# Completion wait of the GpSimd gather stream in the shared edge block: how much of a group must land before the next group is issued

A Trainium2 kernel in raw Bass, reviewed for correctness before it was run.

## The reference

~~~python
import numpy as np
import jax
import jax.numpy as jnp
def _softmax(x, axis=-1):
    return jax.nn.softmax(x, axis=axis)
def _gelu(x):
    return jax.nn.gelu(x, approximate=True)
def _silu(x):
    return jax.nn.silu(x)
def _sigmoid(x):
    return jax.nn.sigmoid(x)
def _layernorm(x, axis=-1, eps=1e-05):
    m = jnp.mean(x, axis=axis, keepdims=True)
    v = jnp.var(x, axis=axis, keepdims=True)
    return (x - m) / jnp.sqrt(v + eps)
def _scatter_add(tgt, idx, src, axis=0):
    return tgt.at[idx].add(src)
def _segment_sum(src, seg, n):
    return jax.ops.segment_sum(src, seg, n)
kernel_name = 'mk_gnn_resnorm_d2_gnn_r8_6b9563'
def setup_inputs(seed: int=0):
    np.random.seed(seed)
    _w = jnp.asarray
    def _rec_inputs():
        import jax
        import jax.numpy as jnp
        _gk = jax.random.key(seed)
        x = -0.0001006 + 1 * jax.random.normal(jax.random.fold_in(_gk, 1), (6250, 96), jnp.float32)
        _s = jax.random.randint(jax.random.fold_in(_gk, 2), (100000,), 0, 6250, jnp.int32)
        _d = jax.random.randint(jax.random.fold_in(_gk, 3), (100000,), 0, 6250, jnp.int32)
        _loop = jnp.arange(6250, dtype=jnp.int32)
        src = jnp.concatenate([_s, _d, _loop])
        dst = jnp.concatenate([_d, _s, _loop])
        _o = jnp.argsort(dst, stable=True)
        src = src[_o]
        dst = dst[_o]
        edge_attr_4 = 0.000714719 + 1.00021 * jax.random.normal(jax.random.fold_in(_gk, 11), (206250, 4), jnp.float32)
        return (x, src, dst, edge_attr_4)
    x, src, dst, edge_attr_4 = _rec_inputs()
    def _L0_gnn_setup():
        import jax, jax.numpy as jnp
        import numpy as np
        EPS = 1e-05
        def _mlp(h, W, b, gamma, beta):
            h = jax.nn.relu(h @ W + b)
            mu = jnp.mean(h, axis=0)
            var = jnp.mean(jnp.square(h - mu), axis=0)
            return gamma * (h - mu) * jax.lax.rsqrt(var + EPS) + beta
        key = jax.random.key(seed)
        ks = jax.random.split(key, 10)
        N, E, C_in, C_out, E_dim = (6250, 100000, 96, 96, 4)
        x = jax.random.normal(ks[0], (N, C_in), dtype=jnp.float32)
        edge_index = jax.random.randint(ks[1], (2, E), 0, N, dtype=jnp.int64)
        edge_attr = jax.random.normal(ks[2], (E, E_dim), dtype=jnp.float32)
        s = lambda fan_in: 1.0 / np.sqrt(fan_in)
        W_node = jax.random.uniform(ks[3], (C_in, C_out), jnp.float32, -s(C_in), s(C_in))
        b_node = jnp.zeros((C_out,), jnp.float32)
        g_node = jnp.ones((C_out,), jnp.float32)
        beta_node = jnp.zeros((C_out,), jnp.float32)
        W_edge = jax.random.uniform(ks[4], (E_dim, C_out), jnp.float32, -s(E_dim), s(E_dim))
        b_edge = jnp.zeros((C_out,), jnp.float32)
        g_edge = jnp.ones((C_out,), jnp.float32)
        beta_edge = jnp.zeros((C_out,), jnp.float32)
        M_in = 2 * C_in + C_out
        W_msg = jax.random.uniform(ks[5], (M_in, C_out), jnp.float32, -s(M_in), s(M_in))
        b_msg = jnp.zeros((C_out,), jnp.float32)
        g_msg = jnp.ones((C_out,), jnp.float32)
        beta_msg = jnp.zeros((C_out,), jnp.float32)
        return dict(x=x, edge_index=edge_index, edge_attr=edge_attr, W_node=W_node, b_node=b_node, g_node=g_node, beta_node=beta_node, W_edge=W_edge, b_edge=b_edge, g_edge=g_edge, beta_edge=beta_edge, W_msg=W_msg, b_msg=b_msg, g_msg=g_msg, beta_msg=beta_msg)
    _L0_gnn_all = _L0_gnn_setup()
    _L0_gnn_in = {k: v for k, v in _L0_gnn_all.items() if k in ('W_node', 'b_node', 'g_node', 'beta_node', 'W_edge', 'b_edge', 'g_edge', 'beta_edge', 'W_msg', 'b_msg', 'g_msg', 'beta_msg')}
    del _L0_gnn_all
    def _L1_gnn_setup():
        import jax, jax.numpy as jnp
        import numpy as np
        N_NODES = 6250
        N_EDGES = 100000
        DIM = 96
        HEADS = 4
        LAYERS = 3
        NEG_SLOPE = 0.2
        def _gat_layer(x, src, dst, W, a_src, a_dst, b):
            N = x.shape[0]
            H, C = a_src.shape
            h = (x @ W).reshape(N, H, C)
            alpha_s = jnp.einsum('nhc,hc->nh', h, a_src)
            alpha_d = jnp.einsum('nhc,hc->nh', h, a_dst)
            e = jax.nn.leaky_relu(alpha_s[src] + alpha_d[dst], NEG_SLOPE)
            m = jax.ops.segment_max(e, dst, num_segments=N)
            m = jnp.where(jnp.isfinite(m), m, 0.0)
            ex = jnp.exp(e - m[dst])
            den = jax.ops.segment_sum(ex, dst, num_segments=N)
            alpha = ex / (den[dst] + 1e-16)
            msg = h[src] * alpha[:, :, None]
            out = jax.ops.segment_sum(msg, dst, num_segments=N)
            return out.reshape(N, H * C) + b
        key = jax.random.key(seed)
        ks = jax.random.split(key, 6)
        C = DIM // HEADS
        x = jax.random.normal(ks[0], (N_NODES, DIM), dtype=jnp.float32)
        edge_index = jax.random.randint(ks[1], (2, N_EDGES), 0, N_NODES, dtype=jnp.int32)
        W = jax.random.normal(ks[2], (LAYERS, DIM, DIM), dtype=jnp.float32) * (1.0 / np.sqrt(DIM))
        att_src = jax.random.normal(ks[3], (LAYERS, HEADS, C), dtype=jnp.float32) * (1.0 / np.sqrt(C))
        att_dst = jax.random.normal(ks[4], (LAYERS, HEADS, C), dtype=jnp.float32) * (1.0 / np.sqrt(C))
        bias = jnp.zeros((LAYERS, DIM), dtype=jnp.float32)
        return {'x': x, 'edge_index': edge_index, 'W': W, 'att_src': att_src, 'att_dst': att_dst, 'bias': bias}
    _L1_gnn_all = _L1_gnn_setup()
    _L1_gnn_in = {k: v for k, v in _L1_gnn_all.items() if k in ('W', 'att_src', 'att_dst', 'bias')}
    del _L1_gnn_all
    return {'x': x, 'src': src, 'dst': dst, 'edge_attr_4': edge_attr_4, 'L0_gnn_W_node': _L0_gnn_in['W_node'], 'L0_gnn_b_node': _L0_gnn_in['b_node'], 'L0_gnn_g_node': _L0_gnn_in['g_node'], 'L0_gnn_beta_node': _L0_gnn_in['beta_node'], 'L0_gnn_W_edge': _L0_gnn_in['W_edge'], 'L0_gnn_b_edge': _L0_gnn_in['b_edge'], 'L0_gnn_g_edge': _L0_gnn_in['g_edge'], 'L0_gnn_beta_edge': _L0_gnn_in['beta_edge'], 'L0_gnn_W_msg': _L0_gnn_in['W_msg'], 'L0_gnn_b_msg': _L0_gnn_in['b_msg'], 'L0_gnn_g_msg': _L0_gnn_in['g_msg'], 'L0_gnn_beta_msg': _L0_gnn_in['beta_msg'], 'L1_gnn_W': _L1_gnn_in['W'], 'L1_gnn_att_src': _L1_gnn_in['att_src'], 'L1_gnn_att_dst': _L1_gnn_in['att_dst'], 'L1_gnn_bias': _L1_gnn_in['bias']}
def reference(x, src, dst, edge_attr_4, L0_gnn_W_node, L0_gnn_b_node, L0_gnn_g_node, L0_gnn_beta_node, L0_gnn_W_edge, L0_gnn_b_edge, L0_gnn_g_edge, L0_gnn_beta_edge, L0_gnn_W_msg, L0_gnn_b_msg, L0_gnn_g_msg, L0_gnn_beta_msg, L1_gnn_W, L1_gnn_att_src, L1_gnn_att_dst, L1_gnn_bias):
    import jax
    import jax.numpy as jnp
    def _L0_gnn_ref(x, edge_index, edge_attr, W_node, b_node, g_node, beta_node, W_edge, b_edge, g_edge, beta_edge, W_msg, b_msg, g_msg, beta_msg):
        import jax, jax.numpy as jnp
        import numpy as np
        EPS = 1e-05
        def _mlp(h, W, b, gamma, beta):
            h = jax.nn.relu(h @ W + b)
            mu = jnp.mean(h, axis=0)
            var = jnp.mean(jnp.square(h - mu), axis=0)
            return gamma * (h - mu) * jax.lax.rsqrt(var + EPS) + beta
        node_feat = _mlp(x, W_node, b_node, g_node, beta_node)
        edge_feat = _mlp(edge_attr, W_edge, b_edge, g_edge, beta_edge)
        row, col = (edge_index[0], edge_index[1])
        message = jnp.concatenate([x[row], x[col], edge_feat], axis=1)
        message = _mlp(message, W_msg, b_msg, g_msg, beta_msg)
        agg = jax.ops.segment_sum(message, col, num_segments=node_feat.shape[0])
        return agg + node_feat
    def _L1_gnn_ref(x, edge_index, W, att_src, att_dst, bias):
        import jax, jax.numpy as jnp
        import numpy as np
        N_NODES = 6250
        N_EDGES = 100000
        DIM = 96
        HEADS = 4
        LAYERS = 3
        NEG_SLOPE = 0.2
        def _gat_layer(x, src, dst, W, a_src, a_dst, b):
            N = x.shape[0]
            H, C = a_src.shape
            h = (x @ W).reshape(N, H, C)
            alpha_s = jnp.einsum('nhc,hc->nh', h, a_src)
            alpha_d = jnp.einsum('nhc,hc->nh', h, a_dst)
            e = jax.nn.leaky_relu(alpha_s[src] + alpha_d[dst], NEG_SLOPE)
            m = jax.ops.segment_max(e, dst, num_segments=N)
            m = jnp.where(jnp.isfinite(m), m, 0.0)
            ex = jnp.exp(e - m[dst])
            den = jax.ops.segment_sum(ex, dst, num_segments=N)
            alpha = ex / (den[dst] + 1e-16)
            msg = h[src] * alpha[:, :, None]
            out = jax.ops.segment_sum(msg, dst, num_segments=N)
            return out.reshape(N, H * C) + b
        src = edge_index[0]
        dst = edge_index[1]
        for l in range(W.shape[0]):
            x = jax.nn.relu(_gat_layer(x, src, dst, W[l], att_src[l], att_dst[l], bias[l]))
        return x
    edge_index = jnp.stack([src, dst])
    x = _layernorm(x + _L0_gnn_ref(x, edge_index, edge_attr_4, L0_gnn_W_node, L0_gnn_b_node, L0_gnn_g_node, L0_gnn_beta_node, L0_gnn_W_edge, L0_gnn_b_edge, L0_gnn_g_edge, L0_gnn_beta_edge, L0_gnn_W_msg, L0_gnn_b_msg, L0_gnn_g_msg, L0_gnn_beta_msg), axis=-1)
    x = _layernorm(x + _L1_gnn_ref(x, edge_index, L1_gnn_W, L1_gnn_att_src, L1_gnn_att_dst, L1_gnn_bias), axis=-1)
    return x
_drawn_inputs = setup_inputs
def setup_inputs(seed=0):
    import zlib
    import numpy as np
    out = dict(_drawn_inputs(seed))
    spreads = {'L0_gnn_b_node': (0.0, 0.8),
     'L0_gnn_g_node': (1.0, 0.6),
     'L0_gnn_beta_node': (0.0, 0.8),
     'L0_gnn_b_edge': (0.0, 0.1),
     'L0_gnn_g_edge': (1.0, 0.2),
     'L0_gnn_beta_edge': (0.0, 0.389),
     'L0_gnn_b_msg': (0.0, 0.1),
     'L0_gnn_g_msg': (1.0, 0.2),
     'L0_gnn_beta_msg': (0.0, 0.1),
     'L1_gnn_bias': (0.0, 0.1)}
    factors = {'L1_gnn_att_dst': 8.0}
    for name, (base, spread) in spreads.items():
        noise = np.random.default_rng([zlib.crc32(name.encode()), seed]).standard_normal(out[name].shape)
        drawn = base * np.exp(spread * noise) if base else spread * noise
        out[name] = jnp.asarray(drawn.astype(out[name].dtype))
    for name, factor in factors.items():
        out[name] = (out[name] * factor).astype(out[name].dtype)
    return out
~~~

## The kernel before

This version passed the check below.

Parts that the change does not touch are left out, as marked.

~~~python
from contextlib import ExitStack
import concourse.bass as bass
from concourse import mybir
ALU = mybir.AluOpType
ACT = mybir.ActivationFunctionType
AX = mybir.AxisListType
F32 = mybir.dt.float32
I32 = mybir.dt.int32
BF16 = mybir.dt.bfloat16
P = 128
N, E, D, DE = 6250, 206250, 96, 4
LAYERS, H = 3, 4
C = D // H
EPS = 1e-5
SLOPE = 0.2
GAIN = 1 / SLOPE - 1
TPG = 7
GE = P * TPG
NG = -(-E // GE)
EPAD = NG * GE
NT = -(-N // P)
NPAD = NT * P
RING = 8
ERING = RING
CHUNK = 8
NC = -(-NG // CHUNK)
IW = CHUNK * TPG
LAG = 4
WA = 32
NWA = NPAD // WA
SPARE_A = 2
SPARE_M = 2
TW = D + 1 + H
ZW = WA - 1 + P
MW = D + 1
ROW_A = D + 4
ROW_B = D
TBW = WA + 4
PARTS = [(0, 0), (1, 0), (2, 0), (0, 1), (1, 1), (0, 2)]
KE = len(PARTS) * DE
QUADS_A = [[("row", -4), ("row", -3), ("row", -2), ("row", -1)],
# ... lines 42 to 46 left out
QUADS_M = [[("ready", 0), ("ready", 1), ("window", 0), ("window", 1)],
# ... lines 48 to 51 left out
LISTW = 64
AT_A, AT_M = 0, 4 * len(QUADS_A)
TOP = 2 * (NWA + SPARE_A) * ROW_A
BACK, STEPS_AT = 4, 6
PAIRS = NG * NWA // 2 + 2
LIST = -(-PAIRS // P) * P
CH = 512
FULL = E // CH
SPAN = 8
SURE = 4
KG = -(-NG // P)
MASKED = -1e30
FLOOR = 1e20
PENALTY = 3e30
PADDED = 1e9
def gnn_kernel(nc, x, xT, src, dst, edgeT, Wn, bn, gn, betan, We, be, ge, betae,
               Wm, bm, gm, betam, Wl, WlT, att_src, att_dst, bias, out):
    with ExitStack() as ctx:
        def sb(name, shape, dt=F32):
            return ctx.enter_context(nc.sbuf_tensor(name, shape, dt))
        def dram(name, shape, dt=F32):
            return nc.dram_tensor(name, shape, dt).ap()
        names = []
        def sem(name):
            names.append(name)
            return ctx.enter_context(nc.semaphore(name))
# ... lines 78 to 96 left out
        idx = sb("idx", [P, 2, IW], I32)
        rows = sb("rows", [P, RING, TPG, TW])
        XT = sb("XT", [D + 1, NPAD])
        xn = sb("xn", [P, NT, D])
# ... lines 101 to 113 left out
        ps = ctx.enter_context(nc.psum_tensor("ps", [P, 8, 512], F32))
# ... lines 115 to 125 left out
 cols=sb("cols", [D, 8]),
            We6=sb("sWe6", [KE, D]), We_b=sb("sWe_b", [KE, D], BF16),
            WT=sb("sWT", [D, LAYERS, D]), att=sb("att", [D, LAYERS, 2 * H]),
# ... lines 129 to 131 left out
        LOADS = 13 + 2 * H
# ... lines 133 to 143 left out
        LOADED = 16 * (12 + 6 + 2 + 1 + 2 * H + len(PARTS))
        SEG = EPAD * DE // P
# ... lines 146 to 256 left out
        FIELDS = ("q", "group", "base", "ready", "slot", "eslot", "row", "table", "window", "parts", "tile", "within")
        of = {f: work[:, 5120 + 8 * k:5120 + 8 * k + STEPS_AT] for k, f in enumerate(FIELDS)}
        INTS = ("group", "ring", "base", "window", "table", "tile", "within")
# ... lines 260 to 333 left out
        with nc.Block() as block:
            @block.vector
            def _(dve):
# ... lines 337 to 341 left out
                with dve.Fori(0, chunks) as c:
# ... lines 343 to 348 left out
                    OPS = 15
# ... lines 350 to 358 left out
                    link(dve.tensor_copy(int_of["base"], of["base"]))
                    dve.tensor_scalar(int_of["ring"], int_of["group"], RING - 1, None, ALU.bitwise_and)
                    dve.tensor_scalar(int_of["window"], int_of["base"], 5, None, ALU.arith_shift_right)
                    dve.tensor_scalar(int_of["table"], int_of["base"], WA - 1, None, ALU.bitwise_and)
# ... lines 363 to 394 left out
        STACK_AT = (NT + SPARE_M) * MW
        EDGES_AT = STACK_AT + (NWA + SPARE_A) * ROW_B // 2
# ... lines 397 to 413 left out
        TB = 4
        NB = -(-NT // TB)
# ... lines 416 to 439 left out
                dve.memset(lift[:], 0.0)
                dve.wait_ge(s_w, 1)
                got_w = ps[0:D, 6, 0:LAYERS * 2 * H].rearrange("p (l k h) -> p l k h", l=LAYERS, k=2)
                dve.tensor_copy(w_all[0:D, :, D + 1:TW], got_w[:, :, 0, :])
                dve.tensor_copy(z_all[:, :, WA - 1:ZW:WA], got_w[:, :, 1, :])
                for k in range(2):
                    for b, ts in enumerate(tiles):
                        dve.wait_ge(s_t1, k * NB + b + 1)
                        to = stage_m if k == 0 else b_rows
                        dve.tensor_copy(to[:, ts[0]:ts[-1] + 1, :],
                                        ps[:, (k * NB + b) % 2, 0:len(ts) * D].rearrange("p (t c) -> p t c", c=D)).then_inc(s_t2, 1)
                dve.wait_ge(s_t2, 2 * NB)
                split(dve, s_bsplit, b_rows, b_part)
            @block.sync
            def _(sp):
                sp.wait_ge(s_t2, NB)
                sp.dma_start(table_m.rearrange("(t p) c -> p t c", p=P), stage_m).then_inc(s_tab, 16)
                for k in range(3):
                    sp.wait_ge(s_bsplit, 1 + 2 * k)
                    sp.dma_start(b_dram[k].rearrange("(t p) c -> p t c", p=P), b_part[k]).then_inc(s_sent_b, 16)
            @block.scalar
            def _(act):
                for b in range(NB):
                    n = min(512, NPAD - b * 512)
                    act.wait_ge(s_n, b + 1)
                    nc.scalar.activation(nfT[:, b * 512:b * 512 + n], bank(2 + b % 4, D, n), ACT.Relu,
                                         bias=cols[:, 0:1]).then_inc(s_nf, 1)
        TAIL = E - FULL * CH
        MACRO = FULL // SPAN
        REST = FULL - MACRO * SPAN
        e_in = work[0:KE, 0:SPAN * CH].bitcast(BF16).rearrange("p (b n) -> p b n", b=2)
        relu_u = work[0:D, 4704:4704 + 4 * CH].rearrange("p (b n) -> p b n", b=4)
        estat = big[0:D, 0:(FULL + 1) * 6].rearrange("p (n s) -> p n s", s=6)
        s_ein = [sem(f"s_ein{b}") for b in range(2)]
        s_u = sem("s_u")
        s_ru = sem("s_ru")
        s_st = sem("s_st")
        s_ew = sem("s_ew")
        s_sq = sem("s_sq")
        with nc.Block() as block:
            @block.sync
            def _(sp):
                sp.wait_ge(s_parts, 16 * len(PARTS))
                sp.wait_ge(s_sent_b, 16 * 3)
                for k in range(3):
                    sp.dma_start(b_stack[k * WA:(k + 1) * WA, 0:NWA, :], b_dram[k].rearrange("(w n) c -> n w c", n=WA)).then_inc(s_stack, 16)
                for b in range(2):
                    sp.dma_start(e_in[:, b, :], edge_parts[:, b * SPAN * CH:(b + 1) * SPAN * CH]).then_inc(s_ein[b], 16)
                with sp.Fori(1, MACRO // 2) as i:
                    for b in range(2):
                        sp.wait_ge(s_u, 2 * SPAN * i - SPAN + SPAN * b)
                        sp.dma_start(e_in[:, b, :],
                                     edge_parts[:, bass.ds(i * (2 * SPAN * CH) + b * SPAN * CH, SPAN * CH)]).then_inc(s_ein[b], 16)
                sp.wait_ge(s_u, MACRO * SPAN)
                rest = E - MACRO * SPAN * CH
                sp.dma_start(e_in[:, 0, 0:rest], edge_parts[:, MACRO * SPAN * CH:E]).then_inc(s_ein[0], 16)
                sp.wait_ge(s_stack, 16 * 3)
                sp.wait_ge(s_tab, 16)
            @block.tensor
            def _(pe):
                def chunk(b, j, k, n=CH):
                    pe.matmul(bank(k % 4, D, n), wt["We_b"][:], e_in[:, b, j * CH:j * CH + n],
                              start=True, stop=True).then_inc(s_u, 1)
                for b in range(2):
                    pe.wait_ge(s_ein[b], 16)
                    for j in range(SPAN):
                        k = b * SPAN + j
                        if k >= 4:
                            pe.wait_ge(s_ru, k - 3)
                        chunk(b, j, k)
                with pe.Fori(1, MACRO // 2) as i:
                    for b in range(2):
                        pe.wait_ge(s_ein[b], 16 * i + 16)
                        for j in range(SPAN):
                            pe.wait_ge(s_ru, 2 * SPAN * i + (b * SPAN + j - 3))
                            chunk(b, j, j)
                pe.wait_ge(s_ein[0], 16 * (MACRO // 2) + 16)
                for j in range(REST + 1):
                    k = MACRO * SPAN + j
                    pe.wait_ge(s_ru, k - 3)
                    chunk(0, j, k, CH if j < REST else TAIL)
                pe.wait_ge(s_ew, 7)
                pe.matmul(ps[0:D + 1, 7, 0:D], lift[:], wt["W3"][:], start=True, stop=True).then_inc(s_c1, 1)
            @block.scalar
            def _(act):
                def chunk(k, n=CH):
                    nc.scalar.activation(relu_u[:, k % 4, 0:n], bank(k % 4, D, n), ACT.Relu,
                                         bias=cols[:, 3:4]).then_inc(s_ru, 1)
                act.preload_act_table(ACT.Exp)
                for k in range(8):
                    act.wait_ge(s_u, k + 1)
                    if k >= 4:
                        act.wait_ge(s_st, k - 3)
                    chunk(k)
                with act.Fori(1, FULL // 8) as i:
                    for j in range(8):
                        act.wait_ge(s_u, 8 * i + j + 1)
                        act.wait_ge(s_st, 8 * i + (j - 3))
                        chunk(j)
                for k in range(FULL // 8 * 8, FULL + 1):
                    act.wait_ge(s_u, k + 1)
                    act.wait_ge(s_st, k - 3)
                    chunk(k, CH if k < FULL else TAIL)
                act.wait_ge(s_ew, 3)
                nc.scalar.activation(small[0:D, 32:34], small[0:D, 34:36], ACT.Sqrt).then_inc(s_sq, 1)
            @block.vector
            def _(dve):
                with dve.Fori(0, FULL // 4) as i:
                    for j in range(4):
                        dve.wait_ge(s_ru, 4 * i + j + 1)
                        dve.bn_stats(estat[:, bass.ds(4 * i + j, 1), :].rearrange("p n s -> p (n s)"), relu_u[:, j, :]).then_inc(s_st, 1)
                for k in range(FULL // 4 * 4, FULL + 1):
                    dve.wait_ge(s_ru, k + 1)
                    n = CH if k < FULL else TAIL
                    dve.bn_stats(estat[:, k, :], relu_u[:, k % 4, 0:n]).then_inc(s_st, 1)
                dve.wait_ge(s_st, FULL + 1)
                dve.bn_aggr(small[0:D, 36:38], estat.rearrange("p n s -> p (n s)")).then_inc(s_ew, 1)
                dve.wait_ge(s_ew, 1)
                dve.tensor_scalar(small[0:D, 34:36], small[0:D, 36:38], EPS, None, ALU.add).then_inc(s_ew, 2)
                dve.wait_ge(s_sq, 1)
                dve.reciprocal(small[0:D, 38:39], small[0:D, 33:34]).then_inc(s_ew, 1)
                dve.wait_ge(s_ew, 4)
                dve.tensor_tensor(small[0:D, 39:40], small[0:D, 38:39], cols[:, 4:5], ALU.mult).then_inc(s_ew, 1)
                dve.wait_ge(s_ew, 5)
                dve.tensor_scalar(W3s[0:D, :], wt["W3"][:], small[0:D, 39:40], None, ALU.mult)
                dve.tensor_tensor(small[0:D, 40:41], small[0:D, 36:37], small[0:D, 39:40], ALU.mult).then_inc(s_ew, 1)
                dve.wait_ge(s_ew, 6)
                dve.tensor_tensor(lift[:, D:D + 1], cols[:, 5:6], small[0:D, 40:41], ALU.subtract).then_inc(s_ew, 1)
                dve.wait_ge(s_c1, 1)
                dve.tensor_tensor(W3s[D:D + 1, :], ps[D:D + 1, 7, 0:D], rowsb[D:D + 1, 0, :], ALU.add)
        def wait_positive(eng, counted, value, register):
            eng.reg_alu(register, value, 0, ALU.max)
            eng.wait_ge(counted, register)
        sp_wanted, dve_wanted, pe_wanted = (e.alloc_register(f"wanted{k}") for k, e in enumerate((nc.sync, nc.vector, nc.tensor)))
        def edge_block(quads, at_quads, table, width, with_edges, emit, passes):
            s_idx = [emit.sems[f"idx{k}"] for k in range(2)]
            s_gat = [emit.sems[f"gat{k}"] for k in range(RING)]
            s_edge = [emit.sems[f"edge{k}"] for k in range(RING)]
            landed, begun, settled, done, freed = (emit.sems[n] for n in ("landed", "begun", "settled", "done", "freed"))
            with nc.Block() as block:
                @block.sync
                def _(sp):
                    def load_indices(c, b):
                        sp.dma_start(idx[:, b, :], src[:, bass.ds(c * IW, IW)]).then_inc(s_idx[b], 16)
                    def load_edges(g, k):
                        sp.dma_start(edge_ring[:, k * GE:(k + 1) * GE], edge_parts[:, bass.ds(g * GE, GE)]).then_inc(s_edge[k], 16)
                    def hand_over(k, turn):
                        sp.wait_ge(s_gat[k], before[len(range(k, NG, RING))] + turn * (16 * TPG) + 16 * TPG)
                        if with_edges:
                            sp.wait_ge(s_edge[k], turn * 16 + 16)
                        sp.sem_inc(landed, TPG)
                    def release(g, k):
                        _, (end,) = nc.values_load_multi_w_load_instructions(
                            ends[0:1, bass.ds(g, 1)], engines=[sp.engine], min_val=1, max_val=NG * (NWA + 1),
                            skip_runtime_bounds_check_because="every group has one step or more, and no more than the windows")
                        wait_positive(sp, done, end, sp_wanted)
                        sp.sem_inc(freed, 1)
                        if with_edges:
                            load_edges(g + ERING, k)
                    before = {n: passes * (16 * TPG * n) if isinstance(passes, int) else sp.snap(passes * (16 * TPG * n))
                              for n in {len(range(k, NG, RING)) for k in range(RING)}}
                    for c in range(2):
                        load_indices(c, c)
                    if with_edges:
                        for g in range(ERING):
                            load_edges(g, g)
                    for g in range(LAG):
                        hand_over(g, 0)
                    SPAN_G = 2 * CHUNK
                    LOOPS = (NG - LAG - RING) // SPAN_G
                    with sp.Fori(0, LOOPS) as i:
                        for u in range(SPAN_G):
                            k = LAG + u
                            hand_over(k % RING, 2 * i + k // RING)
                            if k % CHUNK == CHUNK - 1:
                                load_indices(2 * i + k // CHUNK + 2, k // CHUNK % 2)
                            release(i * SPAN_G + u, u % RING)
                    for g in range(LAG + LOOPS * SPAN_G, NG):
                        hand_over(g % RING, g // RING)
                        if g % CHUNK == CHUNK - 1 and g // CHUNK + 2 < NC:
                            load_indices(g // CHUNK + 2, g // CHUNK % 2)
                        if g - LAG + RING < NG:
                            release(g - LAG, (g - LAG) % RING)
                @block.gpsimd
                def _(pool):
                    gone = {n: passes * (16 * TPG * n) if isinstance(passes, int) else pool.snap(passes * (16 * TPG * n))
                            for n in {len(range(k, NG, RING)) for k in range(RING)}}
                    def settle(k, turn, n):
                        pool.wait_ge(s_gat[k], gone[len(range(k, NG, RING))] + turn * (16 * TPG) + 16 * n)
                        pool.sem_inc(settled, 1)
                    def gather(g, k, c):
                        if k % CHUNK == 0:
                            pool.wait_ge(s_idx[k // CHUNK], c * 16 + 16)
                        if not (isinstance(g, int) and g < RING):
                            pool.wait_ge(freed, g - (RING - 1))
                        pool.sem_inc(begun, 1)
                        for j in range(TPG):
                            at = k % CHUNK * TPG + j
                            pool.indirect_dma_start(rows[:, k % RING, j, 0:width], None, table,
                                                    bass.IndirectOffsetOnAxis(ap=idx[:, k // CHUNK, at:at + 1], axis=0)).then_inc(s_gat[k % RING], 16)
                        settle(k % RING, 2 * c + k // RING, TPG)
                    for g in range(2 * CHUNK):
                        gather(g, g, 0)
                    with pool.Fori(1, NG // (2 * CHUNK)) as i:
                        for k in range(2 * CHUNK):
                            gather(i * (2 * CHUNK) + k, k, i)
                    for g in range(NG // (2 * CHUNK) * 2 * CHUNK, NG):
                        gather(g, g % (2 * CHUNK), g // (2 * CHUNK))
                def take_pairs(eng, wanted, step):
                    most = PAIRS - 2
                    pairs = SURE + eng.value_load(ctl[0:1, 0:1], min_val=NG // 2 - SURE, max_val=most - SURE)
                    bounds = dict(row=(0, NWA * ROW_A), ready=(TPG, NG * TPG), window=(0, NWA), table=(0, (WA - 1) * TBW),
                                  slot=(0, (RING - 1) * TPG * TW), eslot=(0, (ERING - 1) * GE), parts=(0, NWA * ROW_B),
                                  tile=(0, NT * MW), within=(0, 2 * (P - 1)))
                    def pair(i, parities, live):
                        told = {}
                        if wanted:
                            k0, k1 = wanted[0], wanted[-1] + 1
                            _, values = nc.values_load_multi_w_load_instructions(
                                steps[bass.ds(i, 1), at_quads + 4 * k0:at_quads + 4 * k1], engines=[eng.engine], min_val=0, max_val=TOP,
                                skip_runtime_bounds_check_because="the list is made of steps within these bounds")
                            told |= {e: nc.s_assert_within(v, *bounds[e[0]], skip_runtime_bounds_check_because=
                                                           "the list is made of steps within these bounds")
                                     for e, v in zip(sum(quads[k0:k1], []), values) if e}
                        for par in parities:
                            step(2 * i + par, par, lambda lag: live(par, lag), lambda f, lag: told[f, par - lag])
                    pair(0, (0, 1), lambda par, lag: lag <= par)
                    pair(1, (0, 1), lambda par, lag: lag <= 2 + par)
                    with eng.Fori(2, pairs) as i:
                        pair(i, (0, 1), lambda par, lag: True)
                    pair(pairs, (0, 1), lambda par, lag: lag > par)
                    pair(pairs + 1, (0, 1), lambda par, lag: lag > 2 + par)
                @block.vector
                def _(dve):
                    take_pairs(dve, emit.vector_quads, emit.vector(dve))
                @block.scalar
                def _(act):
                    act.preload_act_table(ACT.Exp)
                    take_pairs(act, emit.scalar_quads, emit.scalar(act))
                @block.tensor
                def _(pe):
                    take_pairs(pe, emit.tensor_quads, emit.tensor(pe))
        shared = {f"{n}{k}": sem(f"{n}{k}") for n in ("gat", "edge") for k in range(RING)}
        shared |= {n: sem(n) for n in ("idx0", "idx1", "landed", "begun", "settled", "done", "freed")}
        cleared = [v for n, v in shared.items() if not n.startswith("gat")]
        step_sems = {n: sem(n) for n in (
            "eq_ready", "low_ready", "win_ready", "eqt_ready", "eqts_ready", "u_ready", "ut_ready", "pre_ready", "v_ready",
            "rr_ready", "s_ready", "inside_ready", "squares_ready", "squares_added")}
        edge_ring = big[0:KE, EDGES_AT:EDGES_AT + ERING * GE // 2].bitcast(BF16)
        eq = work[:, 0:2 * GE].rearrange("p (s j n) -> p s j n", s=2, j=TPG)
        eqT = work[0:3 * WA, 1792:1792 + GE].bitcast(BF16).rearrange("p (s j n) -> p s j n", s=2, j=TPG)
        uT = work[0:D + 1, 2688:2688 + 2 * GE].rearrange("p (s e) -> p s e", s=2)
        vsum = work[:, 4480:4480 + TPG * D].rearrange("p (j c) -> p j c", j=TPG)
        rr = work[:, 5152:5152 + 2 * TPG * MW].rearrange("p (s j c) -> p s j c", s=2, j=TPG)
        squares = work[:, 6510:6510 + TPG * D].rearrange("p (j c) -> p j c", j=TPG)
        square_sums = work[:, 7182:7182 + TPG * D].rearrange("p (j c) -> p j c", j=TPG)
        b_win = work[0:3 * WA, 7854:7854 + D].bitcast(BF16).rearrange("p (s c) -> p s c", s=2)
        b_low = work[0:3 * WA, 7950:7950 + D // 2].bitcast(BF16)
        inside = small[:, 24:24 + 2 * TPG].rearrange("p (s j) -> p s j", s=2)
        selects = select[:].rearrange("p b k -> p (b k)")
        withins = within[:].rearrange("p c k -> p (c k)")
        HALVES = [(0, 4), (4, TPG)]
        def rows_of(slot):
            return rows[:].rearrange("p r j c -> p (r j c)")[:, bass.ds(slot, TPG * TW)].rearrange("p (j c) -> p j c", c=TW)
        class Message:
            sems = shared
            vector_quads, scalar_quads, tensor_quads = (0, 1, 2, 3), (), (4,)
            @staticmethod
            def vector(dve):
                s = step_sems
                def accumulate(k, par, at):
                    dve.wait_ge(s["s_ready"], k + 1)
                    if not (isinstance(k, int) and k == 0):
                        dve.wait_ge(shared["done"], k)
                    low = big[:, bass.ds(at("tile", 2), MW)]
                    high = big[:, bass.ds(at("tile", 2) + MW, MW)]
                    dve.scalar_tensor_tensor(low, ps[:, 6 + par, 0:MW], withins[:, bass.ds(at("within", 2), 1)], low, ALU.mult, ALU.add)
                    dve.scalar_tensor_tensor(high, ps[:, 6 + par, 0:MW], withins[:, bass.ds(at("within", 2) + 1, 1)], high,
                                             ALU.mult, ALU.add).then_inc(shared["done"], 1)
                def add_squares(k, par, at):
                    dve.wait_ge(s["squares_ready"], k + 1)
                    if not (isinstance(k, int) and k == 0):
                        dve.wait_ge(s["squares_added"], k)
                    dve.tensor_tensor(square_sums, square_sums, squares, ALU.add).then_inc(s["squares_added"], 1)
                def match(q, par, at):
                    wait_positive(dve, shared["landed"], at("ready", 0), dve_wanted)
                    d = dstf[:, bass.ds(at("ready", 0), TPG)]
                    for h in range(H):
                        last = dve.scalar_tensor_tensor(
                            eq[:, par, :, h * WA:(h + 1) * WA], d.unsqueeze(2).broadcast_to([P, TPG, WA]),
                            base_w[:, bass.ds(at("window", 0), 1)],
                            selects[:, bass.ds(at("table", 0), WA)].unsqueeze(1).broadcast_to([P, TPG, WA]),
                            ALU.subtract, ALU.is_equal)
                    last.then_inc(s["eq_ready"], 1)
                    if not (isinstance(q, int) and q == 0):
                        dve.wait_ge(s["win_ready"], q)
                    dve.tensor_scalar(b_low, b_all[:, bass.ds(at("parts", 0) + ROW_B, D)],
                                      selects[0:3 * WA, bass.ds(at("table", 0) + WA + 1, 1)], None, ALU.mult).then_inc(s["low_ready"], 1)
                    dve.wait_ge(s["eq_ready"], q + 1)
                    dve.tensor_reduce(inside[:, par], eq[:, par, :, 0:WA], AX.X, ALU.add).then_inc(s["inside_ready"], 1)
                    dve.wait_ge(s["low_ready"], q + 1)
                    dve.scalar_tensor_tensor(b_win[:, par], b_all[:, bass.ds(at("parts", 0), D)],
                                             selects[0:3 * WA, bass.ds(at("table", 0) + WA, 1)], b_low,
                                             ALU.mult, ALU.add).then_inc(s["win_ready"], 1)
                def add_source(k, par, at):
                    if not (isinstance(k, int) and k == 0):
                        dve.wait_ge(s["rr_ready"], k)
                    for half, (j0, j1) in enumerate(HALVES):
                        dve.wait_ge(s["pre_ready"], 2 * k + half + 1)
                        ins = dve.tensor_tensor(
                            vsum[:, j0:j1, :],
                            ps[:, 4 + half, 0:(j1 - j0) * D].rearrange("p (j c) -> p j c", c=D),
                            rows_of(at("slot", 1))[:, j0:j1, 0:D], ALU.add)
                    ins.then_inc(s["v_ready"], 1)
                    dve.wait_ge(s["v_ready"], k + 1)
                    dve.wait_ge(s["inside_ready"], k + 1)
                    if not (isinstance(k, int) and k < 2):
                        dve.wait_ge(s["squares_ready"], k - 1)
                    dve.scalar_tensor_tensor(rr[:, par, :, 0:D], vsum, 0.0, inside[:, par].unsqueeze(2).broadcast_to([P, TPG, D]),
                                             ALU.max, ALU.mult).then_inc(s["rr_ready"], 1)
                def step(q, par, live, at):
                    if live(2):
                        accumulate(q - 2, (par - 2) % 2, at)
                    if live(0):
                        match(q, par, at)
                    if live(2):
                        add_squares(q - 2, (par - 2) % 2, at)
                    if live(1):
                        add_source(q - 1, (par - 1) % 2, at)
                return step
            @staticmethod
            def scalar(act):
                s = step_sems
                def copy_match(q, par, at):
                    act.wait_ge(s["eqt_ready"], q + 1)
                    if not (isinstance(q, int) and q < 2):
                        act.wait_ge(s["pre_ready"], 2 * q - 2)
                    nc.scalar.activation(eqT[:, par].rearrange("p j n -> p (j n)"),
                                         ps[0:3 * WA, 0:2, :].rearrange("p b n -> p (b n)")[:, 0:GE], ACT.Copy).then_inc(s["eqts_ready"], 1)
                def edge_relu(q, par, at):
                    act.wait_ge(s["u_ready"], q + 1)
                    if not (isinstance(q, int) and q < 2):
                        act.wait_ge(s["pre_ready"], 2 * q - 2)
                    nc.scalar.activation(uT[0:D, par].rearrange("p (b n) -> p b n", b=2), ps[0:D, 2:4, 0:GE // 2], ACT.Relu,
                                         bias=cols[:, 3:4]).then_inc(s["ut_ready"], 1)
                def square(k, par, at):
                    act.wait_ge(s["rr_ready"], k + 1)
                    if not (isinstance(k, int) and k == 0):
                        act.wait_ge(s["squares_added"], k)
                    nc.scalar.activation(squares, rr[:, par, :, 0:D], ACT.Square).then_inc(s["squares_ready"], 1)
                def step(q, par, live, at):
                    if live(0):
                        edge_relu(q, par, at)
                    if live(0):
                        copy_match(q, par, at)
                    if live(1):
                        square(q - 1, (par - 1) % 2, at)
                return step
            @staticmethod
            def tensor(pe):
                s = step_sems
                def turn_match(q, par, at):
                    pe.wait_ge(s["eq_ready"], q + 1)
                    if not (isinstance(q, int) and q == 0):
                        pe.wait_ge(s["eqts_ready"], q)
                    for j in range(TPG):
                        last = pe.transpose(ps[0:3 * WA, j // 4, (j % 4) * P:(j % 4 + 1) * P],
                                            eq[:, par, j, 0:3 * WA], ident[:])
                    last.then_inc(s["eqt_ready"], 1)
                def edge_product(q, par, at):
                    wait_positive(pe, shared["landed"], at("ready", 0), pe_wanted)
                    if not (isinstance(q, int) and q == 0):
                        pe.wait_ge(s["ut_ready"], q)
                    for half in range(2):
                        last = pe.matmul(bank(2 + half, D, GE // 2), wt["We_b"][:],
                                         edge_ring[:, bass.ds(at("eslot", 0) + half * (GE // 2), GE // 2)],
                                         start=True, stop=True)
                    last.then_inc(s["u_ready"], 1)
                def message_product(k, par, at):
                    pe.wait_ge(s["eqts_ready"], k + 1)
                    pe.wait_ge(s["ut_ready"], k + 1)
                    pe.wait_ge(s["win_ready"], k + 1)
                    if not (isinstance(k, int) and k == 0):
                        pe.wait_ge(s["v_ready"], k)
                    ut = uT[:, par].rearrange("p (e j) -> p j e", j=TPG)
                    for half, (j0, j1) in enumerate(HALVES):
                        for j in range(j0, j1):
                            o = ps[:, 4 + half, (j - j0) * D:(j - j0 + 1) * D]
                            pe.matmul(o, ut[:, j, :], W3s[:], start=True, stop=False)
                            last = pe.matmul(o, eqT[:, par, j, :], b_win[:, par], start=False, stop=True)
                        last.then_inc(s["pre_ready"], 1)
                def node_sums(k, par, at):
                    pe.wait_ge(s["rr_ready"], k + 1)
                    if not (isinstance(k, int) and k < 2):
                        pe.wait_ge(shared["done"], k - 1)
                    for j in range(TPG):
                        last = pe.matmul(ps[:, 6 + par, 0:MW], eq[:, par, j, :], rr[:, par, j, :], start=(j == 0), stop=(j == TPG - 1))
                    last.then_inc(s["s_ready"], 1)
                def step(q, par, live, at):
                    if live(2):
                        node_sums(q - 2, (par - 2) % 2, at)
# ... lines 841 to 961 left out
        NEGMAX, BASE, LOGIT = D + 1, D + 2, D + 3
# ... lines 963 to 1134 left out
        WPB = 512 // WA
        WB = -(-NWA // WPB)
# ... lines 1137 to 1266 left out
_RENAME = dict(
# ... lines 1268 to 1271 left out
_ORDER = ["x", "xT", "src", "dst", "edgeT", "Wn", "bn", "gn", "betan", "We", "be", "ge", "betae",
          "Wm", "bm", "gm", "betam", "Wl", "WlT", "att_src", "att_dst", "bias"]
def kernel(**inputs):
# ... lines 1275 to 1291 left out
    for name in _ORDER:
        a = _np.ascontiguousarray(given[name])
        arrays[f"in_{name}_dram"] = a
        args.append(nc.dram_tensor(f"in_{name}_dram", a.shape, _mybir.dt.from_np(a.dtype), kind="ExternalInput").ap())
    args.append(nc.dram_tensor("out_0_dram", (N, D), _mybir.dt.float32, kind="ExternalOutput").ap())
# ... lines 1297 to 1300 left out
~~~

## The change

The edge block gathers source rows for 231 groups of 896 edges. GpSimd issues seven indirect DMAs per group into an eight-slot ring, and each slot has its own completion semaphore. The change lets GpSimd go on to the next group's gathers while the last gather of the current group is still in flight, so that descriptor generation overlaps the tail of the transfer. The sync engine still waits for the full group in `hand_over` before it tells the consumers that the rows have landed.

~~~diff
--- before.py
+++ after.py
@@ -636,9 +636,9 @@
                         for j in range(TPG):
                             at = k % CHUNK * TPG + j
                             pool.indirect_dma_start(rows[:, k % RING, j, 0:width], None, table,
                                                     bass.IndirectOffsetOnAxis(ap=idx[:, k // CHUNK, at:at + 1], axis=0)).then_inc(s_gat[k % RING], 16)
-                        settle(k % RING, 2 * c + k // RING, TPG)
+                        settle(k % RING, 2 * c + k // RING, TPG - 1)
                     for g in range(2 * CHUNK):
                         gather(g, g, 0)
                     with pool.Fori(1, NG // (2 * CHUNK)) as i:
                         for k in range(2 * CHUNK):
~~~

## The check

The check is the build for the chip, then a run in the instruction-level simulator with its race detector on. The run must end, and the outputs must be finite and agree with the reference within bounds. The ways it can end:

A. it passes
B. a data race: two accesses to the same memory (SBUF, PSUM or DRAM) that nothing orders, a PSUM bank conflict among them
C. a semaphore race: a wait that different increments can meet, or an increment or clear that is not ordered with a wait and can change what the wait sees
D. deadlock or hang: instructions wait on each other for ever, whether the build finds the cycle, the simulator stops, or the run times out
E. NaN or inf turns up in an output or on the way
F. wrong values: finite, but they differ from the reference by more than the check allows
G. a read of memory that was never written or still holds another tile's data, or an access out of bounds
H. the build refuses the kernel: no space, an operand or instruction that the hardware rules do not allow, or a check of the builder such as low-precision accumulation
I. the chip stops the program with an error

## The review, before the run

The change touches one argument. `settle(k % RING, 2 * c + k // RING, TPG - 1)` makes GpSimd wait for 6 × 16 = 96 above the slot's base instead of 7 × 16 = 112.

**Row data.** The gathers write `rows[:, k % RING, j, 0:width]`. The consumers shown wait on `landed`. SP raises it in `hand_over` after `sp.wait_ge(s_gat[k], before[...] + turn * (16 * TPG) + 16 * TPG)`, which is still the full 112. No consumer in the visible code waits on `settled`, so visible reads of `rows` stay ordered after all seven gathers.

**Slot reuse.** `gather(g)` waits `freed >= g - 7`, so `release(g - 8)` has run. `release(g - 8)` follows `hand_over(g - 4)` on SP, so group g-8 was fully waited for and its steps are done. No overlap in a slot.

**Index buffers.** `load_indices(c + 2, b)` is issued only after `hand_over` of the chunk's last group, and SP hands groups over in order. All gathers that read that half of `idx` have completed. Safe.

**Counts.** NG = 231, so slots 0 to 6 take 29 groups and slot 7 takes 28, which `len(range(k, NG, RING))` gives. GpSimd issues 16 groups, then 13 trips of 16, then groups 224 to 230 at turn 28. The increments are unchanged, so `gone` and `before` still match across passes. On turn 1 the wait is 112 + 96 = 208, and the first 112 is certain through `freed`.

**Hang.** A lower threshold cannot block where the higher one passed. The last group's seventh gather is still covered by SP before the block ends.

**The semaphore itself.** This place deserves the least trust. At `settle` for group 0, seven DMAs are in flight, each adding 16 to `s_gat[0]`, and the wait asks for 96. Any six of the seven can meet it, so there are seven possible sets.

The DMA page of the Trainium skill (DMA: Bandwidth & Descriptors) says that one queue does not fix completion order. It adds that an intermediate semaphore value does not tell which bytes have landed, because a later DMA's engine completions can fill the count. Issuing all seven from GpSimd is therefore no proof that the first six are the ones counted.

Before the change the threshold equalled everything issued on that semaphore, so only one set could satisfy it. Now the wait is ambiguous, and GpSimd continues with `pool.sem_inc(settled, 1)` while the seventh increment is unordered with that wait. The later full wait on SP repairs the data ordering but does not make this wait unambiguous. A detector that checks semaphores as well as memory should report it at the first group.

The rest of the visible kernel avoids partial counts on DMA semaphores. `s_sent_b` is waited for at 16 × 3 even though each `b_stack` part needs only one transfer. `s_ein`, `s_idx` and `s_edge` have one semaphore per buffer, with the next increment issued only after the previous wait. No visible line suggests that partial DMA waits are accepted.

**What could make it pass.** The detector might treat completions of one GpSimd queue as ordered, or might ignore a wait that guards no memory access. The values would then be unchanged. An omitted line might also use `settled` as a guard for `rows` or `table`, which would turn this into a data race.

**Untouched.** Shapes, dtypes, PSUM banks, numerics and initialisation are as in the passing version. A few more gathers can be in flight at once, which is unlikely to matter.

Chances: A 0.19, B 0.05, C 0.71, D 0.01, E 0.005, F 0.015, G 0.01, H 0.005, I 0.005.

Forecast: C

## The result

The version failed with a semaphore race.

~~~text
SemaphoreRace: Pool (I-1684) waits for semaphore $134 gat0 >= 96, which can be met by Pool (I-1664) (incremented it to 16), Pool (I-1667) (incremented it to 32), Pool (I-1670) (incremented it to 48), Pool (I-1673) (incremented it to 64), Pool (I-1676) (incremented it to 80), Pool (I-1679) (incremented it to 96) and also by Pool (I-1667) (incremented it to 32), Pool (I-1670) (incremented it to 48), Pool (I-1673) (incremented it to 64), Pool (I-1676) (incremented it to 80), Pool (I-1679) (incremented it to 96), Pool (I-1682) (incremented it to 112): on hardware the wait may pass after either.
~~~

## The repair

A later version passed the same check. Against the failing version:

~~~diff
--- before.py
+++ after.py
@@ -631,19 +631,20 @@
                         if k % CHUNK == 0:
                             pool.wait_ge(s_idx[k // CHUNK], c * 16 + 16)
                         if not (isinstance(g, int) and g < RING):
                             pool.wait_ge(freed, g - (RING - 1))
                         pool.sem_inc(begun, 1)
                         for j in range(TPG):
                             at = k % CHUNK * TPG + j
                             pool.indirect_dma_start(rows[:, k % RING, j, 0:width], None, table,
                                                     bass.IndirectOffsetOnAxis(ap=idx[:, k // CHUNK, at:at + 1], axis=0)).then_inc(s_gat[k % RING], 16)
-                        settle(k % RING, 2 * c + k // RING, TPG - 1)
+                            if j == 0 and not (isinstance(g, int) and g == 0):
+                                settle((k - 1) % RING, 2 * c + (k - 1) // RING, TPG)
                     for g in range(2 * CHUNK):
                         gather(g, g, 0)
                     with pool.Fori(1, NG // (2 * CHUNK)) as i:
                         for k in range(2 * CHUNK):
                             gather(i * (2 * CHUNK) + k, k, i)
                     for g in range(NG // (2 * CHUNK) * 2 * CHUNK, NG):
                         gather(g, g % (2 * CHUNK), g // (2 * CHUNK))
                 def take_pairs(eng, wanted, step):
                     most = PAIRS - 2
~~~

## Why

**Fault.** The changed line is `settle(k % RING, 2 * c + k // RING, TPG - 1)`. Inside `settle`, GpSimd waits on the slot's semaphore for `gone[...] + turn * (16 * TPG) + 16 * n`.

With n = 6 in the first group of the first pass, `gone` is 0 and the turn is 0. The wait is therefore `gat0 >= 96`, the wait named in the message. Group 8, the next user of slot 0, would wait for 112 + 96 = 208, so the message concerns group 0.

Before that wait, the loop `for j in range(TPG)` has issued seven indirect DMAs. Each ends in `.then_inc(s_gat[k % RING], 16)`, for a total of 112. The message lists them: I-1664 to I-1682 in steps of three.

Any six of the seven reach 96. The tool names two such sets, one without I-1682 and one without I-1664. Because both can satisfy the wait, it does not establish which gathers are complete.

Before the change n was 7. The wait for 112 equalled everything issued on `gat0`, so only one set could meet it.

The later full wait in `hand_over` does not help here. It is on SP, and it orders the data for the consumers, not the increments against GpSimd's wait. By the code the same ambiguity recurs at every group; the message names the first.

**Repair.** The lines that matter replace the threshold `TPG - 1` with `TPG` and direct the wait to the previous group: `settle((k - 1) % RING, 2 * c + (k - 1) // RING, TPG)`. All seven gathers of that group must now be in.

The one gather issued before this wait belongs to the current group and increments `s_gat[k % RING]`, a different semaphore. The previous group's slot receives its next gather in the same pass only eight groups later, behind `pool.wait_ge(freed, g - (RING - 1))`. Nothing else in flight can meet the wait, so this is a cure and not a silencing.

The arithmetic also holds at the wrap. For k = 0 and c = i, the slot is 7 and the turn is 2i − 1, which is group 16i − 1.

The placement under `if j == 0` is not what removes the race. It keeps the overlap the change wanted: the first gather of a group is issued before the previous group is fully in. With the repair, up to eight gathers may be outstanding; in the failing version, where each earlier group could leave a gather unfinished until SP's wait, there could be more. The `g == 0` exception exists because the first group has no predecessor in the pass.

Group 230 is no longer settled by GpSimd, so `settled` gains 230 per pass instead of 231. SP still waits for that group in `hand_over`.

Restoring `TPG` at the old place also cures it: that is the earlier version, which passed, without the overlap.

**Not settled.** Whether any omitted line waits on `settled`, and what GpSimd's wait is for, cannot be seen. No timing is shown, so the gain from the overlap is unknown.

## On a chip

Nothing in the visible code shows that the early wait would harm data on a chip: GpSimd would go on sooner to another slot, while SP still waits for all 112 before `sp.sem_inc(landed, TPG)`. The wait itself really is ambiguous there, since the Trainium skill's DMA page (DMA: Bandwidth & Descriptors) says that intermediate counts do not tell which bytes have landed. An omitted line that trusted `settled` could turn this into stale reads, but none is shown.

## The review in hindsight

The review was right. The deciding step was to set the threshold against everything outstanding: "seven DMAs are in flight, each adding 16 to `s_gat[0]`, and the wait asks for 96. Any six of the seven can meet it". It kept this apart from the data question: it showed that SP's full wait in `hand_over` protects `rows`, and still did not let that excuse GpSimd's own wait. That separation is why it chose C and not A or B.

One small imprecision: "seven possible sets" counts whole DMAs. The skill page it relies on says that each of 16 engines posts its own +1 on GpSimd's path, so on a chip 96 could be reached with several gathers each partly in. This makes the wait weaker than that count says, as the review's next paragraph allows when it speaks of engine completions filling the count, and does not alter the verdict.

## What to carry to other kernels

When a wait on a DMA semaphore is lowered below the total already issued on it, count the increments in flight: if more are outstanding than the wait needs, different sets can meet it, even from one issuing engine. A full wait elsewhere may keep the data safe and still leave this wait racy. One way to run ahead of a transfer is to issue the next one on a different semaphore and then wait for the earlier one's full count, as the repair does; check also that the next one writes a different buffer and that nothing more is issued on the earlier semaphore before that wait.
